# A change to a kernel

A Trainium2 kernel in Tile for eight cores. Each change is traced through the code before it is run; then its result is given, and at the end why.

## The inputs

From the reference program:

~~~python
kernel_name = 'mk_audio_tower_d1_tok_audfeat1024_r4_910d22'
~~~

The reference program's inputs, by name, type and shape, before any split over the cores:

~~~text
x: bfloat16 [32, 250, 256]
L0_tok_ln_gamma: bfloat16 [512]
L0_tok_ln_beta: bfloat16 [512]
L0_tok_W: bfloat16 [256, 512]
L0_tok_b: bfloat16 [256]
L0_attn_W_q: bfloat16 [256, 256]
L0_attn_W_k: bfloat16 [256, 256]
L0_attn_W_v: bfloat16 [256, 256]
L0_attn_b_q: bfloat16 [256]
L0_attn_b_k: bfloat16 [256]
L0_attn_b_v: bfloat16 [256]
L0_ffn_shared_up: bfloat16 [1024, 256]
L0_ffn_shared_gate: bfloat16 [1024, 256]
L0_ffn_shared_down: bfloat16 [256, 1024]
L0_ffn_routed_up: bfloat16 [7, 1024, 256]
L0_ffn_routed_gate: bfloat16 [7, 1024, 256]
L0_ffn_routed_down: bfloat16 [7, 256, 1024]
L0_ffn_router_w: bfloat16 [7, 256]
~~~

## The kernel

This version passes the check below.

~~~python
from concourse import bass, mybir
from concourse.dve_ops import TENSOR_TENSOR_REDUCE
from concourse.libnrt import PhysicalAddress, get_dma_mask_from_physical, logical_to_physical_core_id
from concourse.masks import make_identity
F32 = mybir.dt.float32
BF = mybir.dt.bfloat16
F16 = mybir.dt.float16
I32 = mybir.dt.int32
ACT = mybir.ActivationFunctionType
ALU = mybir.AluOpType
AX = mybir.AxisListType
CORES = ("core_a", "core_b", "hbm")
NB, T, D, FI, E, DFF = 4, 125, 256, 512, 7, 1024
TOK = NB * T
SL = 2 * TOK
GROUP = [list(range(8))]
GROUPS = [[7], [0, 1], [2, 3, 4], [5, 6]]
def input_shard_spec():
    return {
        "x": (CORES, None, None),
        "L0_ffn_shared_gate": (CORES, None),
        "L0_ffn_shared_up": (CORES, None),
        "L0_ffn_shared_down": (None, CORES),
        "L0_ffn_routed_gate": (None, CORES, None),
        "L0_ffn_routed_up": (None, CORES, None),
        "L0_ffn_routed_down": (None, None, CORES),
    }
def two(ap):
    return ap.rearrange("p (j t) -> p j t", j=2)
def kernel(tc, ins, outs):
    nc = tc.nc
    with (
        tc.sbuf_pool(name="const", bufs=1) as cp,
        tc.sbuf_pool(name="work", bufs=2) as wp,
        tc.psum_pool(name="psum", bufs=1) as pp,
    ):
        k = Kernel(tc, nc, ins, outs[0], cp, wp, pp)
        with tc.manual_schedule(engines={nc.tensor.engine, nc.scalar.engine, nc.vector.engine, nc.gpsimd.engine}):
            with tc.sbuf_pool(name="early", bufs=1) as ep:
                k.front(ep)
            with tc.sbuf_pool(name="late", bufs=1, reuse_waits="tile") as lp:
                k.ffn(lp)
class Kernel:
    def __init__(self, tc, nc, ins, out, cp, wp, pp):
        self.tc, self.nc, self.ins, self.out = tc, nc, ins, out
        self.cp, self.wp, self.pp = cp, wp, pp
    def bank(self, shape, dt, tag="g"):
        return self.pp.tile(shape, dt, name=tag, tag=tag, bufs=4 if tag == "g" else 2)
    def front(self, ep):
        nc, ins, cp, wp, tc = self.nc, self.ins, self.cp, self.wp, self.tc
        zero = ep.tile([128, 512], BF, name="zero")
        nc.vector.memset(zero[:], 0.0)
        xt = ep.tile([T, NB, FI], BF, name="xt")
        wtok = ep.tile([128, 2, FI], BF, name="wtok")
        xin = [ins["x"][b].rearrange("(t r) c -> t (r c)", r=2) for b in range(NB)]
        nc.scalar.preload_act_table_set("natural_log_exp_and_others")
        nc.scalar.dma_start(out=xt[:, 1, :], in_=xin[1])
        nc.scalar.dma_start(out=wtok[:], in_=ins["L0_tok_W"].rearrange("(k p) f -> p k f", p=128))
        for b in (0, 2, 3):
            nc.sync.dma_start(out=xt[:, b, :], in_=xin[b])
        gb = cp.tile([8, 128], BF, name="gb")
        rows = cp.tile([16, 128], BF, name="rows")
        nc.gpsimd.dma_start(out=gb[0:4, :], in_=ins["L0_tok_ln_gamma"].rearrange("(c p) -> c p", p=128))
        nc.gpsimd.dma_start(out=gb[4:8, :], in_=ins["L0_tok_ln_beta"].rearrange("(c p) -> c p", p=128))
        ident = self.ident = cp.tile([128, 128], BF, name="ident")
        make_identity(nc, ident[:])
        eps = cp.tile([128, 1], F32, name="eps")
        nc.gpsimd.memset(eps[:], 1e-5)
        ones = cp.tile([1, 128], BF, name="ones")
        nc.gpsimd.memset(ones[:], 1.0)
        btok = cp.tile([1, D], BF, name="btok")
        nc.gpsimd.dma_start(out=btok[:], in_=ins["L0_tok_b"].rearrange("(o d) -> o d", o=1))
        nc.gpsimd.dma_start(out=rows[0:2, :], in_=ins["L0_attn_b_q"].rearrange("(c p) -> c p", p=128))
        nc.gpsimd.dma_start(out=rows[2:16, :], in_=ins["L0_ffn_router_w"].rearrange("e (c p) -> (e c) p", p=128))
        bv = cp.tile([T, D], BF, name="bv")
        nc.gpsimd.dma_start(out=bv[:], in_=ins["L0_attn_b_v"].rearrange("(o d) -> o d", o=1).broadcast_to([T, D]))
        wq = ep.tile([128, 2, D], BF, name="wq")
        wk = ep.tile([128, 2, D], BF, name="wk")
        wv = ep.tile([128, 2, D], BF, name="wv")
        gn = ep.tile([128, 8, D], BF, name="gn")
        un = ep.tile([128, 8, D], BF, name="un")
        dn = ep.tile([128, 2, 8, 128], BF, name="dn")
        nc.sync.dma_start(out=gn[:, 7, :], in_=ins["L0_ffn_shared_gate"][:, :])
        nc.sync.dma_start(out=un[:, 7, :], in_=ins["L0_ffn_shared_up"][:, :])
        nc.sync.dma_start(out=dn[:, :, 7, :], in_=ins["L0_ffn_shared_down"].rearrange("(k p) f -> p k f", p=128))
        nc.sync.dma_start(out=wq[:], in_=ins["L0_attn_W_q"].rearrange("(k p) f -> p k f", p=128))
        nc.sync.dma_start(out=wk[:], in_=ins["L0_attn_W_k"].rearrange("(k p) f -> p k f", p=128))
        nc.sync.dma_start(out=wv[:], in_=ins["L0_attn_W_v"].rearrange("(k p) f -> p k f", p=128))
        for a, b in ((0, 2), (2, 7)):
            nc.sync.dma_start(out=gn[:, a:b, :], in_=ins["L0_ffn_routed_gate"][a:b].rearrange("e p h -> p e h"))
            nc.sync.dma_start(out=un[:, a:b, :], in_=ins["L0_ffn_routed_up"][a:b].rearrange("e p h -> p e h"))
            for k in range(2):
                nc.sync.dma_start(out=dn[:, k, a:b, :], in_=ins["L0_ffn_routed_down"][a:b, k * 128:(k + 1) * 128, :].rearrange("e p f -> p e f"))
        mine = self.mine = [ep.tile([128, len(g), 768], BF, name=f"mine{i}") for i, g in enumerate(GROUPS)]
        full = self.full = [cp.tile([128, 8, len(g), 768], BF, name=f"full{i}") for i, g in enumerate(GROUPS)]
        self.w = {e: full[i][:, :, j, :] for i, g in enumerate(GROUPS) for j, e in enumerate(g)}
        self.nw = 0
        def warm(n, tag=None):
            junk = self.bank([128, 512], F32) if tag else self.pp.tile([128, 512], F32, name="junk", tag=f"acc{self.nw % 2}")
            self.nw += not tag
            for _ in range(n):
                nc.tensor.matmul(junk[:], zero[:, 0:128], zero[:], start=True, stop=True)
        halves = []
        def wtrans(e, tag=None):
            i, j = next((i, g.index(e)) for i, g in enumerate(GROUPS) if e in g)
            if tag:
                p = self.bank([128, 768], BF, tag)
            else:
                p = self.pp.tile([128, 768], BF, name="wt", tag=f"acc{self.nw % 2}")
                self.nw += 1
            for k in range(2):
                nc.tensor.transpose(p[:, k * 128:(k + 1) * 128], gn[:, e, k * 128:(k + 1) * 128], ident[:])
            for k in range(2):
                nc.tensor.transpose(p[:, 256 + k * 128:256 + (k + 1) * 128], un[:, e, k * 128:(k + 1) * 128], ident[:])
            for k in range(2):
                nc.tensor.transpose(p[:, 512 + k * 128:512 + (k + 1) * 128], dn[:, k, e, :], ident[:])
            for h in range(2):
                halves.append(lambda copy, h=h: copy(mine[i][:, j, h * 384:(h + 1) * 384], p[:, h * 384:(h + 1) * 384]))
        def evac(n=1, copy=nc.scalar.copy):
            for _ in range(n):
                halves.pop(0)(copy)
        def stats(src, mv, j, name):
            st = wp.tile([T, 6], F32, name=name + "st")
            nc.vector.bn_stats(st[:], src)
            return lambda: nc.vector.bn_aggr(mv[:, j, :], st[:])
        def rsqrt(mv, name):
            n = mv.shape[1]
            r = wp.tile([T, n], F32, name=f"{name}rs{n}")
            nc.scalar.activation(r[:], mv[:, :, 1], ACT.Ln, bias=eps[0:T, :])
            nc.scalar.activation(r[:], r[:], ACT.Exp, scale=-0.5)
            return r
        def normalise(dst, src, mv, r, j):
            nc.vector.tensor_scalar(dst, src, mv[:, j, 0:1], r[:, j:j + 1], ALU.subtract, ALU.mult)
        h1 = self.h2 = cp.tile([T, NB, D], F32, name="h1")
        hnT = ep.tile([128, 2, TOK], BF, name="hnT")
        xn = [ep.tile([T, 2, FI], BF, name=f"xn{g}") for g in range(2)]
        hn = [x[:, :, 0:D] for x in xn]
        xnT = [ep.tile([128, 4, 2, T], BF, name=f"xnT{g}") for g in range(2)]
        mv1 = [wp.tile([T, 2, 2], F32, name=f"mv1{g}") for g in range(2)]
        mv2 = [wp.tile([T, 2, 2], F32, name=f"mv2{g}") for g in range(2)]
        mv3 = [wp.tile([T, 2, 2], F32, name=f"mv3{g}") for g in range(2)]
        wtT = ep.tile([128, 4, D], BF, name="wtT")
        wtg = ep.tile([128, 4, D], BF, name="wtg")
        colf = cp.tile([128, 4], F32, name="colf")
        colb = cp.tile([128, 4], BF, name="colb")
        brow = cp.tile([1, D], BF, name="brow")
        S = [slice(2 * g * T, (2 * g + 2) * T) for g in range(2)]
        B2 = [slice(2 * g, 2 * g + 2) for g in range(2)]
        def x_transpose(g, j):
            p = self.bank([128, 4, T + 1], BF)
            for c in range(4):
                nc.tensor.transpose(p[:, c, 0:T], xn[g][:, j, c * 128:(c + 1) * 128], ident[0:T, 0:T])
            return lambda: (nc.scalar.copy if j else nc.vector.tensor_copy)(xnT[g][:, :, j, :], p[:, :, 0:T])
        def project(g, j):
            q = self.bank([T, D], F32)
            for c in range(4):
                nc.tensor.matmul(q[:], xnT[g][:, c, j, :], wtg[:, c, :], start=(c == 0), stop=False)
            def finish():
                nc.tensor.matmul(q[:], ones[:, 0:T], brow[:], start=False, stop=True)
                nc.scalar.activation(h1[:, 2 * g + j, :], q[:], ACT.Relu)
            return finish
        def hn_transpose(g):
            p = self.bank([128, 2, 2, T + 1], BF)
            for c in range(2):
                for j in range(2):
                    nc.tensor.transpose(p[:, c, j, 0:T], hn[g][:, j, c * 128:(c + 1) * 128], ident[0:T, 0:T])
            nc.vector.tensor_copy(hnT[:, :, S[g]].rearrange("p c (j t) -> p c j t", j=2), p[:, :, :, 0:T])
        qT = ep.tile([128, 2, TOK], BF, name="qT")
        kT = ep.tile([128, 2, TOK], BF, name="kT")
        bqs = cp.tile([128, 2], BF, name="bqs")
        rwt = cp.tile([128, 14], BF, name="rwt")
        self.rw = rwt[:].rearrange("p (e c) -> p c e", c=2)
        vt = ep.tile([T, NB, D], BF, name="vt")
        pe = ep.tile([T, NB, T], BF, name="pe")
        peT = ep.tile([T, NB, T], BF, name="peT")
        nmax = cp.tile([T, NB], F32, name="nmax")
        rinv = cp.tile([T, NB], F32, name="rinv")
        onec = cp.tile([128, 1], BF, name="onec")
        nc.gpsimd.memset(onec[:], 1.0)
        hn3 = self.hn3 = cp.tile([T, NB, D], F16, name="hn3")
        hn3T = self.hn3T = cp.tile([128, 2, TOK], BF, name="hn3T")
        ident16 = self.ident16 = cp.tile([128, 128], F16, name="ident16")
        nc.gpsimd.tensor_copy(ident16[:], ident[:])
        def qk(g):
            pk = self.bank([128, 2, 2 * T], F32)
            pq = self.bank([128, 2, 2 * T], F32)
            for p, w in ((pk, wk), (pq, wq)):
                for m in range(2):
                    for k in range(2):
                        nc.tensor.matmul(p[:, m, :], w[:, k, m * 128:(m + 1) * 128], hnT[:, k, S[g]], start=(k == 0), stop=(k == 1))
            nc.scalar.copy(kT[:, :, S[g]], pk[:])
            if g:
                return lambda: nc.vector.tensor_scalar(qT[:, :, S[g]], pq[:], 0.0625, None, ALU.mult)
            return lambda: nc.scalar.activation(qT[:, :, S[g]], pq[:], ACT.Copy, scale=0.0625)
        def values(g):
            p = self.bank([T, 2, D], F32, "m")
            for j in range(2):
                b = 2 * g + j
                for k in range(2):
                    nc.tensor.matmul(p[:, j, :], hnT[:, k, b * T:(b + 1) * T], wv[:, k, :], start=(k == 0), stop=(k == 1))
            return lambda: nc.scalar.copy(vt[:, B2[g], :], p[:])
        def scores(g):
            sp = self.bank([T, 2, T], F32)
            for j in range(2):
                b = 2 * g + j
                kb = slice(b * T, (b + 1) * T)
                for k in range(2):
                    nc.tensor.matmul(sp[:, j, :], bqs[:, k:k + 1].broadcast_to([128, T]), kT[:, k, kb], start=(k == 0), stop=False)
                for k in range(2):
                    nc.tensor.matmul(sp[:, j, :], qT[:, k, kb], kT[:, k, kb], start=False, stop=(k == 1))
            return sp
        def rowmax(g, sp):
            nc.vector.tensor_reduce(nmax[:, B2[g]], sp[:], axis=AX.X, op=ALU.max, negate=True)
            for j in range(2):
                b = 2 * g + j
                nc.scalar.activation(pe[:, b, :], sp[:, j, :], ACT.Exp, bias=nmax[:, b:b + 1])
        def probs(g):
            p = self.bank([T, 2, T + 1], BF)
            for j in range(2):
                nc.tensor.transpose(p[:, j, 0:T], pe[:, 2 * g + j, :], ident[0:T, 0:T])
            nc.vector.tensor_copy(peT[:, B2[g], :], p[:, :, 0:T])
        def attend(g):
            z = self.bank([T, 2], F32, "m")
            p = self.bank([T, 2, D], F32)
            for j in range(2):
                nc.tensor.matmul(z[:, j:j + 1], peT[:, 2 * g + j, :], onec[0:T, :], start=True, stop=True)
            for j in range(2):
                b = 2 * g + j
                nc.tensor.matmul(p[:, j, :], peT[:, b, :], vt[:, b, :], start=True, stop=True)
            def add(j):
                b = 2 * g + j
                nc.vector.scalar_tensor_tensor(h1[:, b, :], p[:, j, :], rinv[:, b:b + 1], h1[:, b, :], ALU.mult, ALU.add)
            return lambda: nc.vector.reciprocal(rinv[:, B2[g]], z[:]), add
        def stats3(g):
            fs = [stats(h1[:, 2 * g + j, :], mv3[g], j, "c") for j in range(2)]
            for f in fs:
                f()
            return rsqrt(mv3[g], "c")
        def ln3(g, r):
            for j in range(2):
                b = 2 * g + j
                normalise(hn3[:, b, :], h1[:, b, :], mv3[g], r, j)
        def hn3_transpose(g):
            p = self.bank([128, 2, 2, T + 1], F16)
            for j in range(2):
                for c in range(2):
                    nc.tensor.transpose(p[:, c, j, 0:T], hn3[:, 2 * g + j, c * 128:(c + 1) * 128], ident16[0:T, 0:T])
            nc.vector.tensor_copy(hn3T[:, :, S[g]].rearrange("p c (j t) -> p c j t", j=2), p[:, :, :, 0:T])
        gather = tc.collective(replica_groups=GROUP, shared_outs=[f[:] for f in full], sems=len(GROUPS))
        cc = gather.__enter__()
        def send(i):
            cc.remote_dma_broadcast_einops(full[i][:], mine[i][:], remote_sem=cc.sems[i], repeat="R p e f -> S p R e f")
        warm(7)
        rp = self.bank([128, 8], BF, "m")
        nc.tensor.transpose(rp[:], gb[:], ident[0:8, 0:8])
        warm(1)
        def norm1(b, r):
            normalise(xn[b // 2][:, b % 2, :], xt[:, b, :], mv1[b // 2], r, b % 2)
        def stats1(b):
            return stats(xt[:, b, :], mv1[b // 2], b % 2, "a")
        def stats2(b):
            return stats(h1[:, b, :], mv2[b // 2], b % 2, "b")
        def scaled(c):
            nc.scalar.activation(wtg[:, c, :], pw[c // 2][:, c % 2, :], ACT.Copy, scale=colf[:, c:c + 1])
        a0 = stats1(0)
        a1 = stats1(1)
        a0()
        a1()
        r = rsqrt(mv1[0], "a")
        nc.vector.tensor_copy(colf[:], rp[:, 0:4])
        a0 = stats1(2)
        pw = []
        for h in range(2):
            p = self.pp.tile([128, 2, D], BF, name="pw", tag=f"acc{self.nw % 2}")
            self.nw += 1
            for c in range(2):
                for k in range(2):
                    nc.tensor.transpose(p[:, c, k * 128:(k + 1) * 128], wtok[:, k, (2 * h + c) * 128:(2 * h + c + 1) * 128], ident[:])
            pw.append(p)
        norm1(0, r)
        norm1(1, r)
        t0 = x_transpose(0, 0)
        t1 = x_transpose(0, 1)
        warm(3, "g")
        a1 = stats1(3)
        for c in range(4):
            scaled(c)
        t0()
        a0()
        a1()
        t1()
        r = rsqrt(mv1[1], "a")
        nc.vector.tensor_copy(colb[:], rp[:, 4:8])
        for h in range(2):
            nc.vector.tensor_copy(wtT[:, 2 * h:2 * h + 2, :], pw[h][:])
        q0 = project(0, 0)
        bp = self.bank([1, D], F32, "m")
        nc.tensor.matmul(bp[:], ones[:, 0:1], btok[:], start=True, stop=False)
        for c in range(4):
            nc.tensor.matmul(bp[:], colb[:, c:c + 1], wtT[:, c, :], start=False, stop=(c == 3))
        nc.scalar.copy(brow[:], bp[:])
        q1 = project(0, 1)
        norm1(2, r)
        norm1(3, r)
        t2 = x_transpose(1, 0)
        t2()
        q0()
        q1()
        t3 = x_transpose(1, 1)
        t3()
        a0 = stats2(0)
        a1 = stats2(1)
        a0()
        a1()
        r = rsqrt(mv2[0], "b")
        q2 = project(1, 0)
        q2()
        q3 = project(1, 1)
        q3()
        wtrans(7)
        warm(1, "g")
        a2 = stats2(2)
        for j in range(2):
            normalise(hn[0][:, j, :], h1[:, j, :], mv2[0], r, j)
        rp = self.bank([128, 16], BF, "m")
        nc.tensor.transpose(rp[:], rows[:], ident[0:16, 0:16])
        a3 = stats2(3)
        hn_transpose(0)
        evac(2)
        send(0)
        a2()
        a3()
        r = rsqrt(mv2[1], "b")
        for j in range(2):
            normalise(hn[1][:, j, :], h1[:, 2 + j, :], mv2[1], r, j)
        nc.vector.tensor_scalar(bqs[:], rp[:, 0:2], 0.0625, None, ALU.mult)
        q0 = qk(0)
        q0()
        hn_transpose(1)
        v0 = values(0)
        sp0 = scores(0)
        rowmax(0, sp0)
        nc.vector.tensor_copy(rwt[:], rp[:, 2:16])
        q1 = qk(1)
        q1()
        for b in range(NB):
            nc.gpsimd.tensor_add(h1[:, b, :], h1[:, b, :], bv[:])
        probs(0)
        v0()
        v1 = values(1)
        sp1 = scores(1)
        recip, add = attend(0)
        v1()
        rowmax(1, sp1)
        self.constants()
        recip()
        add(0)
        add(1)
        wtrans(0)
        wtrans(1)
        evac(2)
        probs(1)
        b0 = stats(h1[:, 0, :], mv3[0], 0, "c")
        b1 = stats(h1[:, 1, :], mv3[0], 1, "c")
        wtrans(2)
        recip, add = attend(1)
        evac(2)
        send(1)
        recip()
        add(0)
        add(1)
        wtrans(3)
        evac(3)
        b0()
        b1()
        r0 = rsqrt(mv3[0], "c")
        b2 = stats(h1[:, 2, :], mv3[1], 0, "c")
        b3 = stats(h1[:, 3, :], mv3[1], 1, "c")
        evac(1)
        wtrans(4)
        wtrans(5, "m")
        wtrans(6, "m")
        warm(3, "g")
        b2()
        b3()
        r1 = rsqrt(mv3[1], "c")
        nb = wp.tile([T, 1], F32, name="nb")
        nc.vector.scalar_tensor_tensor(nb[:], mv3[0][:, 1, 0:1], -1.0, r0[:, 1:2], ALU.mult, ALU.mult)
        nc.scalar.activation(hn3[:, 1, :], h1[:, 1, :], ACT.Identity, scale=r0[:, 1:2], bias=nb[:])
        normalise(hn3[:, 0, :], h1[:, 0, :], mv3[0], r0, 0)
        for j in range(2):
            normalise(hn3[:, 2 + j, :], h1[:, 2 + j, :], mv3[1], r1, j)
        nc.scalar.preload_act_table_set("silu_and_others")
        hn3_transpose(0)
        hn3_transpose(1)
        evac(2)
        evac(2, nc.vector.tensor_copy)
        self.router()
        evac(2)
        send(2)
        send(3)
        for i in range(len(GROUPS)):
            cc.wait_inc(cc.sems[i], 16, acquire=[full[i][:]])
        gather.__exit__(None, None, None)
    def router(self):
        nc, cp = self.nc, self.cp
        lp = self.bank([T, NB, E], F32)
        for b in range(NB):
            for k in range(2):
                nc.tensor.matmul(lp[:, b, :], self.hn3T[:, k, b * T:(b + 1) * T], self.rw[:, k, :], start=(k == 0), stop=(k == 1))
        iot = cp.tile([T, 2, NB, E], F32, name="iot")
        nc.gpsimd.iota(iot[:], pattern=[[0, 2], [0, NB], [1, E]], base=0, channel_multiplier=0, allow_small_or_imprecise_dtypes=True)
        lg = cp.tile([T, NB, 8], F32, name="lg")
        nc.gpsimd.memset(lg[:, :, E:], -3.0e38)
        nc.vector.tensor_copy(lg[:, :, 0:E], lp[:])
        mx = cp.tile([T, NB, 8], F32, name="mx")
        ix = cp.tile([T, NB, 8], mybir.dt.uint32, name="ix")
        for b in range(NB):
            nc.vector.max(mx[:, b, :], lg[:, b, :])
        for b in range(NB):
            nc.vector.max_index(ix[:, b, :], mx[:, b, :], lg[:, b, :])
        top = ix[:, :, 0:2].rearrange("p b i -> p i b").unsqueeze(3).broadcast_to([T, 2, NB, E])
        oh = self.oh = cp.tile([T, 2, NB, E], F32, name="oh")
        lt = cp.tile([T, 2, NB, E], F32, name="lt")
        mk = self.mk = cp.tile([T, NB, E], BF, name="mk")
        cm = self.cm = cp.tile([T, NB, E], BF, name="cm")
        nc.vector.tensor_tensor(oh[:], iot[:], top, ALU.is_equal)
        nc.vector.tensor_tensor(lt[:], iot[:], top, ALU.is_gt)
        nc.vector.tensor_tensor(mk[:], oh[:, 0], oh[:, 1], ALU.add)
        nc.vector.tensor_tensor(cm[:], lt[:, 0], lt[:, 1], ALU.add)
        ld = self.ld = cp.tile([T, NB, E], F32, name="ld")
        nc.vector.tensor_tensor(ld[:], lg[:, :, 0:E], mx[:, :, 0:1].broadcast_to([T, NB, E]), ALU.subtract)
        self.th = cp.tile([T, NB, E], F32, name="th")
    def slots_pe(self):
        nc = self.nc
        mk, cm = self.mk, self.cm
        sl = self.sl = self.bank([T, NB, E], F32, "m")
        nc.tensor.matmul(sl[:], self.upper[0:T, 0:T], mk[:], start=True, stop=False)
        for b in range(3):
            nc.tensor.matmul(sl[:, b + 1:, :], self.allone[0:T, 0:T], mk[:, b:b + 1, :].broadcast_to([T, 3 - b, E]), start=False, stop=False, skip_group_check=True)
        for b in range(NB):
            nc.tensor.matmul(sl[:], self.allone[0:T, 0:T], cm[:, b:b + 1, :].broadcast_to([T, NB, E]), start=False, stop=(b == 3))
        cn = self.cn = self.bank([T, 2, E], F32, "m")
        for i, src in enumerate((mk, cm)):
            for b in range(NB):
                nc.tensor.matmul(cn[:, i, :], self.allone[0:T, 0:T], src[:, b, :], start=(b == 0), stop=(b == 3))
    def constants(self):
        nc, cp = self.nc, self.cp
        allone = self.allone = cp.tile([128, 128], BF, name="allone")
        nc.gpsimd.memset(allone[:], 1.0)
        upper = self.upper = cp.tile([128, 128], BF, name="upper")
        nc.gpsimd.affine_select(upper[:], allone[:], pattern=[[1, 128]], compare_op=ALU.is_gt, fill=0.0, base=0, channel_multiplier=-1)
        slots16 = self.slots16 = cp.tile([T, SL], F16, name="slots16")
        nc.gpsimd.iota(slots16[:], pattern=[[1, SL]], base=0, channel_multiplier=0, allow_small_or_imprecise_dtypes=True)
        slotid = self.slotid = cp.tile([T, 8], F32, name="slotid")
        nc.gpsimd.iota(slotid[:], pattern=[[T, 8]], base=0, channel_multiplier=1, allow_small_or_imprecise_dtypes=True)
        xg = self.xg = cp.tile([128, 2, SL + TOK], BF, name="xg")
        nc.gpsimd.memset(xg[:, :, SL:], 0.0)
        yt = self.yt = [cp.tile([128, 2, TOK], BF, name=f"yt{i}") for i in range(2)]
        for t in yt:
            nc.gpsimd.memset(t[:], 0.0)
    def ffn(self, lp):
        tc, nc, cp, wp, pp = self.tc, self.nc, self.cp, self.wp, self.pp
        slots16, slotid, xg, yt = self.slots16, self.slotid, self.xg, self.yt
        acc = [pp.tile([T, 2, D], F32, name=f"acc{g}", tag=f"acc{g}") for g in range(2)]
        P = cp.tile([T, NB, SL], F16, name="P")
        s12 = cp.tile([T, 2, NB], F32, name="s12")
        cnt = cp.tile([1, 2, 8], I32, name="cnt")
        rng = cp.tile([T, 2, E], F32, name="rng")
        hbufs = [cp.tile([128, 8, TOK], BF, name="hs0"), lp.tile([128, 8, TOK], BF, name="hs1")]
        def slots_dve():
            nc.vector.memset(cnt[:], 1)
            tmp = cp.tile([T, 2, NB, E], F32, name="tmp")
            nc.vector.tensor_tensor(tmp[:], self.oh[:], self.sl[:].unsqueeze(1).broadcast_to([T, 2, NB, E]), ALU.mult)
            nc.vector.reduce_sum(s12[:], tmp[:], axis=AX.X)
            nc.vector.tensor_scalar(cnt[:, 0, 0:E], self.cn[0:1, 0, :], 1.0, None, ALU.max)
            nc.vector.tensor_copy(cnt[:, 1, 0:E], self.cn[0:1, 1, :])
            nc.vector.tensor_copy(rng[:, 0, :], self.cn[:, 1, :])
            nc.vector.tensor_tensor(rng[:, 1, :], self.cn[:, 0, :], rng[:, 0, :], ALU.add)
        pq = [wp.tile([T, TOK], F16, name=f"pq{i}", bufs=1) for i in range(2)]
        def build_p(h, b, eng=nc.vector, q=0):
            c = slice(h * TOK, (h + 1) * TOK)
            eng.tensor_scalar(pq[q][:], slots16[:, c], s12[:, 0, b:b + 1], None, ALU.is_equal)
            eng.tensor_scalar(P[:, b, c], slots16[:, c], s12[:, 1, b:b + 1], None, ALU.is_equal)
            eng.tensor_tensor(P[:, b, c], P[:, b, c], pq[q][:], ALU.add)
        def dispatch(h):
            for d in range(2):
                p = self.bank([128, TOK], F32, "m")
                for b in range(NB):
                    nc.tensor.matmul(p[:], self.hn3[:, b, d * 128:(d + 1) * 128], P[:, b, h * TOK:(h + 1) * TOK], start=(b == 0), stop=(b == 3))
                (nc.vector.tensor_copy if h and d else nc.scalar.copy)(xg[:, d, h * TOK:(h + 1) * TOK], p[:])
        ring = []
        def next_bank(shape, dt):
            ring.append(0)
            i = (len(ring) + 1) % 6
            return self.bank(shape, dt) if len(ring) <= 8 or i < 4 or self.last else pp.tile(shape, dt, name="ga", tag=f"acc{i - 4}")
        self.last = False
        w = self.w[7]
        hs = hbufs[0]
        def sgate(r):
            g = self.bank([128, TOK], F32)
            u = self.bank([128, TOK], F32)
            for k in range(2):
                nc.tensor.matmul(g[:], w[:, r, k * 128:(k + 1) * 128], self.hn3T[:, k, :], start=(k == 0), stop=(k == 1))
            for k in range(2):
                nc.tensor.matmul(u[:], w[:, r, 256 + k * 128:256 + (k + 1) * 128], self.hn3T[:, k, :], start=(k == 0), stop=(k == 1))
            s = wp.tile([128, TOK], BF, name="s")
            v = wp.tile([128, TOK], BF, name="v")
            nc.scalar.activation(s[:], g[:], ACT.Silu)
            nc.scalar.copy(v[:], u[:])
            nc.vector.tensor_tensor(hs[:, r, :], s[:], v[:], ALU.mult)
        def sdown(r):
            for b in range(NB):
                nc.tensor.matmul(acc[b // 2][:, b % 2, :], hs[:, r, b * T:(b + 1) * T], w[:, r, 512:768],
                                 start=(r == 0 and b % 2 == 0), stop=(r == 7), skip_group_check=True)
        why = "counts and offsets of a 500-token top-2 dispatch, clamped to at least 1 when written"
        def load_regs(eng, row, lo, hi):
            return nc.values_load_multi_w_load_instructions(
                cnt[0:1, row, :], engines=[eng.engine], min_val=lo, max_val=hi, skip_runtime_bounds_check_because=why)[1]
        def widths(eng):
            ns = load_regs(eng, 0, 1, TOK)
            for i in range(0, 8, 4):
                eng.move_shape([eng.shape_register(e) for e in range(i, i + 4)], [[(1, ns[e]), (1, 1), (1, 1), (1, 1)] for e in range(i, i + 4)])
        xes, hss, ms = {0: xg[:, :, 0:TOK]}, {}, {}
        def fetch(e):
            xes[e] = wp.tile([128, 2, TOK], BF, name="xe")
            nc.gpsimd.tensor_copy(xes[e][:], xg[:, :, bass.ds(offp[e], TOK)])
        iw = cp.tile([T, 2, 2 * (T + E)], F16, name="iw")
        for q in range(2):
            for c in (0, T + 2 * E):
                nc.gpsimd.tensor_copy(iw[:, q, c:c + T], self.ident16[0:T, 0:T])
        W = iw[:, :, T:T + 2 * E].rearrange("t q (j e) -> t q j e", j=2)
        ws = cp.tile([T, 8], F32, name="ws")
        em = cp.tile([T, 8, E], F32, name="em")
        sw = cp.tile([T, 8, 2, E], F32, name="sw")
        def weight_ops():
            v = nc.vector
            ex = cp.tile([T, NB, E], F32, name="ex")
            den = cp.tile([T, NB, E], F32, name="den")
            zs = cp.tile([T, NB], F32, name="zs")
            ts = cp.tile([T, NB], F32, name="ts")
            em2 = cp.tile([T, 8, E], F32, name="em2")
            sid = slotid[:].unsqueeze(2).broadcast_to([T, 8, E])
            return [
                lambda: v.tensor_scalar(den[:], self.th[:], -1.0, 1.0, ALU.mult, ALU.add),
                lambda: v.reciprocal(den[:], den[:]),
                lambda: v.scalar_tensor_tensor(ex[:], self.th[:], 1.0, den[:], ALU.add, ALU.mult),
                lambda: v.reduce_sum(zs[:], ex[:], axis=AX.X),
                lambda: v.tensor_tensor(ex[:], ex[:], self.mk[:], ALU.mult),
                lambda: v.reduce_sum(ts[:], ex[:], axis=AX.X),
                lambda: v.scalar_tensor_tensor(ts[:], zs[:], 1e-9, ts[:], ALU.mult, ALU.add),
                lambda: v.reciprocal(ts[:], ts[:]),
                lambda: v.tensor_tensor(W, ex[:].rearrange("t (q j) e -> t q j e", j=2), ts[:].rearrange("t (q j) -> t q j", j=2).unsqueeze(3).broadcast_to([T, 2, 2, E]), ALU.mult),
                lambda: v.tensor_tensor(em[:], sid, rng[:, 0:1, :].broadcast_to([T, 8, E]), ALU.is_ge),
                lambda: v.tensor_tensor(em2[:], sid, rng[:, 1:2, :].broadcast_to([T, 8, E]), ALU.is_lt),
                lambda: v.tensor_tensor(em[:], em[:], em2[:], ALU.mult),
            ]
        later = []
        def then(n, op):
            later.append([n, op])
        def run_later():
            for x in [x for x in later if x[0] == 0]:
                x[1]()
            later[:] = [[n - 1, op] for n, op in later if n]
        def block(s):
            for q in range(2):
                p = self.bank([T, 2 * (T + E)], F32, "m") if s < EARLY else next_bank([T, 2 * (T + E)], F32)
                for j in range(2):
                    c = slice(j * T, j * T + T + E)
                    ci = slice(j * (T + E), (j + 1) * (T + E))
                    nc.tensor.matmul(p[:, c], P[:, 2 * q + j, s * T:(s + 1) * T], iw[:, q, ci], start=(j == 0), stop=(j == 1), skip_group_check=True)
                nc.vector.tensor_tensor(sw[:, s, q, :], p[:, T:T + E], em[:, s, :], ALU.mult)
                src = p[:].rearrange("t (j c) -> t j c", j=2)[:, :, 0:T]
                dst = cs[:, s, 2 * q * T:(2 * q + 2) * T].rearrange("t (j c) -> t j c", j=2)
                then(0, lambda copy=(nc.vector.tensor_copy if q else nc.scalar.copy), dst=dst, src=src: copy(dst, src))
            if s == 7:
                then(2, lambda: nc.vector.reduce_sum(ws[:], sw[:].rearrange("t s q e -> t s (q e)"), axis=AX.X))
        cs = lp.tile([T, 8, TOK], BF, name="cs")
        wops = weight_ops()
        EARLY = 1
        pieces = [(0, 0), (0, 1), (0, 2), (0, 3), (1, 0), (1, 1)]
        for r in range(8):
            sgate(r)
            if r == 0:
                nc.scalar.activation(self.th[:], self.ld[:], ACT.Tanh, scale=0.5)
            if r == 1:
                self.slots_pe()
                slots_dve()
                for b in (2, 3):
                    build_p(1, b, nc.gpsimd, 1)
            if 1 <= r < 7:
                build_p(*pieces.pop(0))
            if 2 <= r < 7:
                for _ in range(3 if r > 4 else 2):
                    wops.pop(0)()
            if r == 3:
                widths(nc.tensor)
            if r == 4:
                widths(nc.scalar)
            if r == 5:
                widths(nc.vector)
                offv = load_regs(nc.vector, 1, 0, SL)
                offp = load_regs(nc.gpsimd, 1, 0, SL)
            if r == 6:
                dispatch(0)
            if r >= 7:
                block(r - 7)
            if r >= 2:
                sdown(r - 2)
        def dyn(eng, e, ap):
            return ap.shape_from_register(eng.shape_register(e))
        ya = lp.tile([128, 2, SL + TOK], BF, name="ya")
        ys = lp.tile([T, 8, D], BF, name="ys")
        def rgate(e, r):
            pe = lambda ap: dyn(nc.tensor, e, ap)
            w, x = self.w[e], xes[e]
            if r == 0:
                hss[e] = hbufs[(e + 1) % 2]
            g = next_bank([128, TOK], F32)
            u = next_bank([128, TOK], F32)
            for k in range(2):
                nc.tensor.matmul(pe(g[:]), w[:, r, k * 128:(k + 1) * 128], pe(x[:, k, :]), start=(k == 0), stop=(k == 1))
            for k in range(2):
                nc.tensor.matmul(pe(u[:]), w[:, r, 256 + k * 128:256 + (k + 1) * 128], pe(x[:, k, :]), start=(k == 0), stop=(k == 1))
            s = wp.tile([128, TOK], BF, name="s")
            nc.scalar.activation(dyn(nc.scalar, e, s[:]), dyn(nc.scalar, e, g[:]), ACT.Silu)
            dv = lambda ap: dyn(nc.vector, e, ap)
            nc.vector.custom_op(TENSOR_TENSOR_REDUCE, out=dv(hss[e][:, r, :]), in0=dv(u[:]), in1=dv(s[:]), s0=0.0, s1=1.0)
        def rdown(e, r):
            pe = lambda ap: dyn(nc.tensor, e, ap)
            w = self.w[e]
            if r == 0:
                ms[e] = [self.bank([128, TOK], F32, "m") for c in range(2)]
            for c in range(2):
                nc.tensor.matmul(pe(ms[e][c][:]), w[:, r, 512 + c * 128:512 + (c + 1) * 128], pe(hss[e][:, r, :]), start=(r == 0), stop=(r == 7))
            if r == 7:
                y = yt[e % 2]
                for c in range(2):
                    if c and e == E - 1:
                        nc.vector.tensor_copy(dyn(nc.vector, e, y[:, c, :]), dyn(nc.vector, e, ms[e][c][:]))
                    else:
                        nc.scalar.activation(dyn(nc.scalar, e, y[:, c, :]), dyn(nc.scalar, e, ms[e][c][:]), ACT.Copy)
                if e >= E - 2:
                    then(0, lambda: nc.vector.tensor_copy(ya[:, :, bass.ds(offv[e], TOK)], y[:]))
                else:
                    nc.gpsimd.tensor_copy(ya[:, :, bass.ds(offp[e], TOK)], y[:])
        def slots_major(s):
            p = self.bank([T, D], BF)
            for c in range(2):
                nc.tensor.transpose(p[:, c * 128:(c + 1) * 128], ya[:, c, s * T:(s + 1) * T], self.ident[:])
            if s % 2:
                nc.vector.tensor_scalar(ys[:, s, :], p[:], ws[:, s:s + 1], None, ALU.mult)
            else:
                nc.scalar.activation(ys[:, s, :], p[:], ACT.Copy, scale=ws[:, s:s + 1])
        sums = []
        def add_block(b, s):
            if not sums:
                sums.extend(pp.tile([T, 2, D], F32, name=f"sum{g}", tag=f"acc{g}") for g in range(2))
            nc.tensor.matmul(sums[b // 2][:, b % 2, :], cs[:, s, b * T:(b + 1) * T], ys[:, s, :], start=(s == 0 and b % 2 == 0), stop=(s == 7), skip_group_check=True)
        def add_blocks(lo, hi):
            for s in range(lo, hi):
                for b in range(NB):
                    add_block(b, s)
        pending = []
        sh = lp.tile([T, NB, D], F32, name="sh")
        fin = [lp.tile([T, D], BF, name=f"fin{b}") for b in range(NB)]
        allf = [lp.tile([T, 7, D], BF, name=f"allf{b}") for b in range(NB)]
        when = [(1, 2), (1, 6), (2, 4), (3, 3), (4, 1), (4, 5), (5, 3)]
        sdown(6)
        for e in range(E):
            self.last = e == E - 1
            for r in range(8):
                rgate(e, r)
                run_later()
                if (e, r) == (0, 0):
                    sdown(7)
                if (e, r) == (0, 0):
                    dispatch(1)
                if e == 0 and 2 <= r < 4:
                    nc.scalar.copy(sh[:, 2 * r - 4:2 * r - 2, :], acc[r - 2][:])
                if (e, r) == (0, 5):
                    fetch(1)
                if r == 0 and 1 <= e < E - 1:
                    fetch(e + 1)
                if e == 1 and 2 <= r < 4:
                    g = slice(2 * r - 4, 2 * r - 2)
                    nc.gpsimd.tensor_tensor(self.h2[:, g, :], sh[:, g, :], self.h2[:, g, :], ALU.add)
                if (e, r) in when:
                    block(1 + when.index((e, r)))
                if e == 6 and r >= 5:
                    slots_major(r - 5)
                    if r == 7:
                        slots_major(3)
                pending.append((e, r))
                while len(pending) > (4 if pending[0][1] == 0 else 3):
                    rdown(*pending.pop(0))
        for x in pending:
            rdown(*x)
        run_later()
        add_blocks(0, 2)
        for s in range(4, 8):
            slots_major(s)
        for b in (0, 2):
            for s in (2, 3):
                add_block(b, s)
        for b in (0, 2, 1, 3):
            for s in range(2 if b % 2 else 4, 8):
                add_block(b, s)
            nc.vector.tensor_tensor(fin[b][:], sums[b // 2][:, b % 2, :], self.h2[:, b, :], ALU.add)
        self.deliver(fin, allf)
    def deliver(self, fin, allf):
        tc, nc = self.tc, self.nc
        o = self.out.rearrange("(r b) t d -> b t r d", b=NB)
        order = (0, 2, 1, 3)
        with tc.collective(replica_groups=GROUP, shared_outs=[a[:] for a in allf], sems=NB) as cc:
            for arm in tc.SwitchCoreId([nc.gpsimd.engine, nc.sync.engine], n=256):
                rank = arm.logical % 8
                chip = arm.logical - rank
                phys = [logical_to_physical_core_id(chip + r, arm.node_id_4, trn_type="TRN2") for r in range(8)]
                masks = [get_dma_mask_from_physical(p, phys[0]) for p in phys]
                assert phys[rank] == arm.pa.phys
                to = PhysicalAddress.from_phys(phys[0])
                if rank:
                    for b in order:
                        cc.remote_dma(allf[b][:, rank - 1, :], fin[b][:], remote_sem=cc.sems[b], pid=to.pnc, routing_id=to.rid, dma_engine_mask=masks[rank])
                else:
                    inc = sum(m.bit_count() for m in masks[1:])
                    cc.wait_entry_barrier(synchronizes=[a[:] for a in allf])
                    for b in order:
                        nc.sync.dma_start(out=o[b][:, 0], in_=fin[b][:])
                    for b in order:
                        cc.wait_inc(cc.sems[b], inc, acquire=[allf[b][:]])
                    for b in order:
                        nc.sync.dma_start(out=o[b][:, 1:], in_=allf[b][:])
~~~

## The check

Each version is built for the chip and then run in the instruction-level simulator with its race detector on. The run must end, and the outputs must be finite and agree with the reference within bounds. A version can fail by a data race, a semaphore race, a deadlock, NaN or inf, wrong values, a read of memory that it has not written, or a refusal by the build. The simulator fills memory that was never written with NaN and refuses most reads of bytes that still belong to an earlier tile. Tile gives a tile its slot at its first write; tiles of one tag take their slots in the order in which the code first writes them, while other ready work may be reordered; a deadlock over slots is found when the kernel is built. The race detector takes semaphore waits and drains, with what follows from them, as order. Queue order serves between TensorE's matmuls and transposes, except in the row-tile case below; on another engine it does not order a compute instruction's write after an earlier compute instruction's read, whatever the distance. It also counts as data races, when nothing orders them, two engines on one PSUM bank and 32-partition quadrant, reads included; two matmuls from different row tiles of one tiling mode into one bank and quadrant; and two Pool instructions in which different Q7 cores both read or both write the same 16 partitions, the cores being counted from each operand's start partition. A wait on an engine's compute instruction covers its earlier compute instructions. Most reads of SBUF or PSUM bytes last written under another tensor's name are refused, padding included.

## Change 1, to the kernel above

~~~diff
--- before.py
+++ after.py
@@ -483,8 +483,8 @@
             eng.tensor_scalar(pq[q][:], slots16[:, c], s12[:, 0, b:b + 1], None, ALU.is_equal)
             eng.tensor_scalar(P[:, b, c], slots16[:, c], s12[:, 1, b:b + 1], None, ALU.is_equal)
             eng.tensor_tensor(P[:, b, c], P[:, b, c], pq[q][:], ALU.add)
-        def dispatch(h):
-            for d in range(2):
+        def dispatch(h, ds=(0, 1)):
+            for d in ds:
                 p = self.bank([128, TOK], F32, "m")
                 for b in range(NB):
                     nc.tensor.matmul(p[:], self.hn3[:, b, d * 128:(d + 1) * 128], P[:, b, h * TOK:(h + 1) * TOK], start=(b == 0), stop=(b == 3))
@@ -492,8 +492,8 @@
         ring = []
         def next_bank(shape, dt):
             ring.append(0)
-            i = (len(ring) + 1) % 6
-            return self.bank(shape, dt) if len(ring) <= 8 or i < 4 or self.last else pp.tile(shape, dt, name="ga", tag=f"acc{i - 4}")
+            i = (len(ring) - 1) % 6
+            return self.bank(shape, dt) if i < 4 or self.last else pp.tile(shape, dt, name="ga", tag=f"acc{i - 4}")
         self.last = False
         w = self.w[7]
         hs = hbufs[0]
@@ -667,17 +667,16 @@
         allf = [lp.tile([T, 7, D], BF, name=f"allf{b}") for b in range(NB)]
         when = [(1, 2), (1, 6), (2, 4), (3, 3), (4, 1), (4, 5), (5, 3)]
         sdown(6)
+        dispatch(1, (0,))
+        sdown(7)
+        for g in range(2):
+            nc.scalar.copy(sh[:, 2 * g:2 * g + 2, :], acc[g][:])
+        dispatch(1, (1,))
         for e in range(E):
             self.last = e == E - 1
             for r in range(8):
                 rgate(e, r)
                 run_later()
-                if (e, r) == (0, 0):
-                    sdown(7)
-                if (e, r) == (0, 0):
-                    dispatch(1)
-                if e == 0 and 2 <= r < 4:
-                    nc.scalar.copy(sh[:, 2 * r - 4:2 * r - 2, :], acc[r - 2][:])
                 if (e, r) == (0, 5):
                     fetch(1)
                 if r == 0 and 1 <= e < E - 1:
~~~

### Trace

1. The diff, hunk by hunk.
 - `dispatch(h, ds=(0, 1))`: the loop over `d` takes its range from an argument. It touches PSUM tag `m`, reads `hn3` and `P`, writes `xg`.
 - `next_bank`: the index becomes `(len(ring) - 1) % 6` and the `len(ring) <= 8` clause goes. Tags `g`, `acc0`, `acc1`.
 - Before the expert loop, after `sdown(6)`: `dispatch(1, (0,))`, `sdown(7)`, two `nc.scalar.copy` into `sh` from `acc[0]` and `acc[1]`, `dispatch(1, (1,))`.
 - Inside the loop, `sdown(7)`, `dispatch(1)` and the two `sh` copies at `e == 0` are removed. `run_later()` stays after `rgate(e, r)`.

2. The ring. Old: calls 1 to 8 give `g`, call 9 has i = 10 % 6 = 4, so `acc0`, call 10 `acc1`. New: calls 1 to 4 have i = 0..3, so `g`; call 5 has i = 4, `acc0`; call 6 has i = 5, `acc1`; call 7 is back at `g`. Each `rgate` makes two calls, so calls 5 and 6 are `g` and `u` of `rgate(0, 2)`. A middle trip: `rgate(1, 2)` makes calls 21 and 22, i = 2 and 3, both `g`. `block(1)` follows at (1, 2) with calls 23 and 24, i = 4 and 5, so `acc0` and `acc1`. In e = 6 `self.last` sends everything to `g`.

3. Can `rgate(0, 2)` take `acc0` while the shared accumulator is still there? The accumulator `acc[0]` is last written by `sdown(7)` and last read by the copy `nc.scalar.copy(sh[:, 0:2, :], acc[0][:])`. Both now stand before the loop in the code, hence before `ga` is first written. The slot order is consistent, and `acc1` is the same. This one closes on the moved copies. `sums` takes the acc tags only after the loop, and the last `ga` tiles in e = 5 have their readers issued before that.

4. `sdown(7)` reads `hs[:, 7, :]`, written by `sgate(7)` in the shared loop, which precedes it. The `acc` group then has all of r = 0..7 with `stop=(r == 7)` before the copies. `hs` is `hbufs[0]`; expert 0 uses `hbufs[1]`, and expert 1 takes `hbufs[0]` later, after `sdown(7)`. Values are sound.

5. `sh` is an `lp` tile created just above (`sh = lp.tile(...)` precedes the added lines), and its reader on gpsimd at e = 1 is unchanged. Operand shapes are `[125, 2, 256]` fp32 on both sides, PSUM to SBUF on ScalarE, which is legal.

6. `dispatch(1, ...)` reads `P[:, b, 500:1000]`. The pieces list builds (1, 0) and (1, 1) at r = 5, 6; gpsimd builds (1, 2) and (1, 3) at r = 1. All precede. `xg` columns 500..999 are first needed by `fetch(1)` at (0, 5), still later. `d = 0` copies on scalar, `d = 1` on vector, as before.

7. Now tag `m`, two slots. Its users in `ffn` ahead of the added lines, in first-write order: `sl` and `cn` (`slots_pe` at r = 1), two tiles of `dispatch(0)` at r = 6, two tiles of `block(0)` at r = 7, because `block(r - 7)` gives s = 0 and `s < EARLY` with `EARLY = 1` picks `self.bank(..., "m")`. After them comes `dispatch(1, (0,))`, a third tile since `dispatch(0)`. It needs one of the two slots that `block(0)` holds.

8. Who frees the `block(0)` tiles? Each has two readers: `nc.vector.tensor_tensor(sw[:, s, q, :], p[:, T:T + E], ...)`, issued at once, and the copy into `cs`, which is not issued there: `then(0, lambda copy=(nc.vector.tensor_copy if q else nc.scalar.copy), ...)` only appends to `later`. Is `run_later()` called anywhere in the shared loop, or between it and the new lines? The shared loop over r has none, nor do `sdown(6)` or the tile declarations. The first call is in the expert loop, after `rgate(0, 0)`. In the old text `dispatch(1)` came after that call, with both copies already issued. In the new text `dispatch(1, (0,))` comes before it.

9. Can the late copies be executed early all the same? `ffn` runs under `tc.manual_schedule` naming the tensor, scalar, vector and gpsimd engines, so those queues keep code order.
 - Slot of q = 0: its copy is on scalar. Ahead of it on scalar stand the `xg` copy of `dispatch(1, (0,))`, the two `sh` copies and the Silu of `rgate(0, 0)`. The `xg` copy reads the PSUM tile that `dispatch(1, (0,))` must write, which waits for a slot.
 - Slot of q = 1: its copy is on vector. Ahead of it on vector stand the `xg` copy of `dispatch(1, (1,))` and the `custom_op` of `rgate(0, 0)`. Both read PSUM tiles whose matmuls stand on TensorE behind the first matmul of `dispatch(1, (0,))`.
 So whichever slot is awaited, its release is behind the waiter.

10. Could TensorE go past the blocked matmul? `manual_schedule` names the tensor engine, so its queue keeps code order and nothing behind that matmul is issued first. Nothing else releases an `m` slot: the tiles of `dispatch(0)` have been succeeded by those of `block(0)`, and `sl` and `cn` earlier still. The tag is `bufs=2` by `bank`, so there is no third slot.

11. Does the failure come as another kind, such as a late copy reading bytes of another tile? A tile keeps its slot until all of its accessors are done, the delayed copies included, so the new tile never takes the slot early. It is a cycle over slots, present on every schedule. The remaining change, `dispatch(1, (1,))` taking another `m` tile, lies behind the same block.

12. Weighing: the ring shift, the moved `sh` copies and the `xg` writes hold. The early `dispatch(1, (0,))` needs an `m` slot whose release was postponed through `later` to a point after it in every queue. The forecast is a deadlock over slots, found while the kernel is built.

Verdict before the run: it deadlocks (chance of passing: 3 in 100).

### Result

The version deadlocked.

~~~text
concourse.bass_interp.DeadlockException: Deadlock detected!
Tile m_956 (needed by I-957, InstMatmult from kernel.py::490) is waiting for a slot of tag 'm' (without tag= or offset=, a tile's tag is its name) of pool 'psum' (bufs=2); all of that tag's slots are held by m_929, m_933.
If the tiles on a line above must be live at the same time, raise bufs= for their tag or give some of them another tag.
Core 0, ins I-958, InstMatmult from kernel.py::490 deadlocked waiting for instruction I-957, InstMatmult from kernel.py::490 to start in instruction I-958
Core 0, ins I-959, InstMatmult from kernel.py::490 deadlocked waiting for instruction I-958, InstMatmult from kernel.py::490 to start in instruction I-959
Core 0, ins I-961, InstTensorCopy from kernel.py::491 deadlocked waiting for instruction I-960, InstMatmult from kernel.py::490 to complete in instruction I-961
Core 0, ins I-962, InstMatmult from kernel.py::514 deadlocked waiting for instruction I-960, InstMatmult from kernel.py::490 to start in instruction I-962
Core 0, ins I-963, InstMatmult from kernel.py::514 deadlocked waiting for instruction I-962, InstMatmult from kernel.py::514 to start in instruction I-963
Core 0, ins I-964, InstMatmult from kernel.py::514 deadlocked waiting for instruction I-963, InstMatmult from kernel.py::514 to start in instruction I-964
Core 0, ins I-966, InstTensorCopy from kernel.py::673 deadlocked waiting for instruction I-962, InstMatmult from kernel.py::514 to complete in instruction I-966
Core 0, ins I-966, InstTensorCopy from kernel.py::673 deadlocked waiting for instruction I-963, InstMatmult from concourse/ker
~~~

## Trying a fix

Steps 8 and 9 found this: m_956, first written by I-957, is the tile of `dispatch(1, (0,))`; m_929 and m_933 are `block(0)`'s two. One `run_later()` before that dispatch queues both postponed copies ahead of the waiter and covers `dispatch(1, (1,))` too.

~~~diff
--- before.py
+++ after.py
@@ -668,4 +668,5 @@
         when = [(1, 2), (1, 6), (2, 4), (3, 3), (4, 1), (4, 5), (5, 3)]
         sdown(6)
+        run_later()
         dispatch(1, (0,))
         sdown(7)
~~~

Both `m` tiles of `block(0)` get their last readers before `dispatch(1, (0,))`, so each slot can free. `later` holds only those two copies, and the first call in the loop then finds it empty. The copies first write `cs` before `hs1`, in separate bytes of `late`. All 110 ring calls before expert 6 come in pairs, and the moved `sh` copies free `acc0` and `acc1`. A hidden fault in the untested ring remains the risk, but a small one. Chance of passing: 90 in 100.

The patched version passed the check.

The run confirms that the early flush cures the fault for the check, with the shifted ring, the moved `sh` copies and the split `dispatch` all kept; the patched version was not run on a chip. It gives up the postponement of `block(0)`'s two copies past `rgate(0, 0)`, and no part of the change. The ring shift and the moved `sh` copies passed only together, so neither is proven alone.

## Why change 1 failed

The rule that decides the case is that a tile keeps its slot until all of its accessors are done, and a reader still waiting in a Python list counts as one once `run_later()` issues it, here behind the waiter. The message shows the first half in "all of that tag's slots are held by"; the fixed order of the queues follows from `manual_schedule` in the code. Before the change, `run_later()` in trip (0, 0) stood ahead of `dispatch(1)` and protected these lines.

On a chip. The build stops while the instructions are being ordered, so no program exists and nothing reaches a chip.

The trace in hindsight. Step 8 decided it, by asking where `run_later()` is first called, and step 9 closed the cycle on both the scalar and the vector queue; both hold. Step 9 takes queue order from the name and engine list of `manual_schedule`, an inference that the printed part of the message bears out for TensorE, where I-962 waits for I-960 to start; for the scalar and vector queues the support is the patch, which only moves the two copies ahead of the dispatch and passes. The patched version keeps what steps 2 to 6 judged sound, and passes as a whole.

To carry over. When a tile's allocation is moved earlier past a flush of deferred operations, list what is still queued there and see whether those operations are the last readers of tiles holding slots of the same tag.
